# Ordering of the tensor engine's expert-count product against readers of its shared PSUM bank, in a hand-synchronised adaLN block with attention and routed experts

A Trainium2 kernel in raw Bass, reviewed for correctness before it was run.

## The reference

~~~python
import numpy as np
import jax
import jax.numpy as jnp
def _softmax(x, axis=-1):
    return jax.nn.softmax(x, axis=axis)
def _gelu(x):
    return jax.nn.gelu(x, approximate=True)
def _silu(x):
    return jax.nn.silu(x)
def _sigmoid(x):
    return jax.nn.sigmoid(x)
def _layernorm(x, axis=-1, eps=1e-05):
    m = jnp.mean(x, axis=axis, keepdims=True)
    v = jnp.var(x, axis=axis, keepdims=True)
    return (x - m) / jnp.sqrt(v + eps)
def _scatter_add(tgt, idx, src, axis=0):
    return tgt.at[idx].add(src)
def _segment_sum(src, seg, n):
    return jax.ops.segment_sum(src, seg, n)
kernel_name = 'mk_adaln_d1_jaxref_r8_3dc76e'
def setup_inputs(seed: int=0):
    np.random.seed(seed)
    _w = jnp.asarray
    def _L0_attn_setup():
        import jax, jax.numpy as jnp
        import numpy as np
        B, L, H = (8, 256, 128)
        MASK_IDENTITY = True
        key = jax.random.key(seed)
        ks = jax.random.split(key, 7)
        s = 1.0 / np.sqrt(H)
        return {'x': jax.random.normal(ks[0], (B, L, H), dtype=jnp.float32), 'Wq': jax.random.uniform(ks[1], (H, H), jnp.float32, -s, s), 'bq': jax.random.uniform(ks[2], (H,), jnp.float32, -s, s), 'Wk': jax.random.uniform(ks[3], (H, H), jnp.float32, -s, s), 'bk': jax.random.uniform(ks[4], (H,), jnp.float32, -s, s), 'Wv': jax.random.uniform(ks[5], (H, H), jnp.float32, -s, s), 'bv': jax.random.uniform(ks[6], (H,), jnp.float32, -s, s)}
    _L0_attn_in = _L0_attn_setup()
    def _L0_ffn_setup():
        import jax, jax.numpy as jnp
        import numpy as np
        H = 128
        I = 256
        E = 8
        B, S = (2, 512)
        EPS = 1e-05
        INIT = 0.02
        def _layernorm(x, w, b):
            mu = jnp.mean(x, axis=-1, keepdims=True)
            var = jnp.mean(jnp.square(x - mu), axis=-1, keepdims=True)
            return (x - mu) * jax.lax.rsqrt(var + EPS) * w + b
        key = jax.random.key(seed)
        ks = jax.random.split(key, 9)
        return {'hidden_states': jax.random.normal(ks[0], (B, S, H), jnp.float32), 'ln_w': jnp.ones((H,), jnp.float32), 'ln_b': jnp.zeros((H,), jnp.float32), 'router_w': jax.random.normal(ks[1], (H, E), jnp.float32) * INIT, 'gate_w': jax.random.normal(ks[2], (E, H, I), jnp.float32) * INIT, 'up_w': jax.random.normal(ks[3], (E, H, I), jnp.float32) * INIT, 'down_w': jax.random.normal(ks[4], (E, I, H), jnp.float32) * INIT, 'sh_gate': jax.random.normal(ks[5], (H, I), jnp.float32) * INIT, 'sh_up': jax.random.normal(ks[6], (H, I), jnp.float32) * INIT, 'sh_down': jax.random.normal(ks[7], (I, H), jnp.float32) * INIT}
    _L0_ffn_in = _L0_ffn_setup()
    _L0_c = _w((lambda *s: np.random.randn(*s).astype(np.float32) * 0.05)(4, 128))
    _L0_wmod = _w((lambda *s: np.random.randn(*s).astype(np.float32) * 0.05)(128, 6 * 128) * 128 ** (-0.5))
    _d = {'L0_attn_x': _L0_attn_in['x'], 'L0_attn_Wq': _L0_attn_in['Wq'], 'L0_attn_bq': _L0_attn_in['bq'], 'L0_attn_Wk': _L0_attn_in['Wk'], 'L0_attn_bk': _L0_attn_in['bk'], 'L0_attn_Wv': _L0_attn_in['Wv'], 'L0_attn_bv': _L0_attn_in['bv'], 'L0_ffn_ln_w': _L0_ffn_in['ln_w'], 'L0_ffn_ln_b': _L0_ffn_in['ln_b'], 'L0_ffn_router_w': _L0_ffn_in['router_w'], 'L0_ffn_gate_w': _L0_ffn_in['gate_w'], 'L0_ffn_up_w': _L0_ffn_in['up_w'], 'L0_ffn_down_w': _L0_ffn_in['down_w'], 'L0_ffn_sh_gate': _L0_ffn_in['sh_gate'], 'L0_ffn_sh_up': _L0_ffn_in['sh_up'], 'L0_ffn_sh_down': _L0_ffn_in['sh_down'], 'L0_c': _L0_c, 'L0_wmod': _L0_wmod}
    _x0 = _d['L0_attn_x']
    _d['L0_attn_x'] = jax.random.normal(jax.random.fold_in(jax.random.key(seed), 1), (4, 512, 128), dtype=_x0.dtype)
    del _x0
    return _d
def reference(L0_attn_x, L0_attn_Wq, L0_attn_bq, L0_attn_Wk, L0_attn_bk, L0_attn_Wv, L0_attn_bv, L0_ffn_ln_w, L0_ffn_ln_b, L0_ffn_router_w, L0_ffn_gate_w, L0_ffn_up_w, L0_ffn_down_w, L0_ffn_sh_gate, L0_ffn_sh_up, L0_ffn_sh_down, L0_c, L0_wmod):
    def _L0_attn_ref(x, Wq, bq, Wk, bk, Wv, bv):
        import jax, jax.numpy as jnp
        import numpy as np
        B, L, H = (8, 256, 128)
        MASK_IDENTITY = True
        q = jnp.einsum('blh,oh->blo', x, Wq) + bq
        k = jnp.einsum('blh,oh->blo', x, Wk) + bk
        v = jnp.einsum('blh,oh->blo', x, Wv) + bv
        hidden = q.shape[-1]
        attn = jnp.einsum('blh,bmh->blm', q / hidden, k)
        if MASK_IDENTITY:
            mask_value = -jnp.finfo(attn.dtype).max
            eye = jnp.eye(attn.shape[-1], dtype=bool)
            attn = jnp.where(eye[None, :, :], mask_value, attn)
        attn = jax.nn.softmax(attn, axis=-1)
        return jnp.einsum('blm,bmh->blh', attn, v)
    def _L0_ffn_ref(hidden_states, ln_w, ln_b, router_w, gate_w, up_w, down_w, sh_gate, sh_up, sh_down):
        import jax, jax.numpy as jnp
        import numpy as np
        H = 128
        I = 256
        E = 8
        B, S = (2, 512)
        EPS = 1e-05
        INIT = 0.02
        def _layernorm(x, w, b):
            mu = jnp.mean(x, axis=-1, keepdims=True)
            var = jnp.mean(jnp.square(x - mu), axis=-1, keepdims=True)
            return (x - mu) * jax.lax.rsqrt(var + EPS) * w + b
        b, s, h = hidden_states.shape
        normed = _layernorm(hidden_states, ln_w, ln_b)
        xf = normed.reshape(-1, h)
        logits = xf @ router_w
        top_idx = jnp.argmax(logits, axis=-1)
        top_score = jax.nn.sigmoid(jnp.max(logits, axis=-1))
        def body(acc, ew):
            g, u, d, e = ew
            w = jnp.where(top_idx == e, top_score, 0.0)[:, None]
            xe = xf * w
            hmid = jax.nn.silu(xe @ g) * (xe @ u)
            return (acc + hmid @ d, None)
        routed, _ = jax.lax.scan(body, jnp.zeros_like(xf), (gate_w, up_w, down_w, jnp.arange(E)))
        shared = jax.nn.silu(xf @ sh_gate) * (xf @ sh_up) @ sh_down
        moe_out = (routed + shared).reshape(b, s, h)
        return hidden_states + moe_out
    x = L0_attn_x
    mod = (_silu(L0_c) @ L0_wmod).reshape(L0_c.shape[0], 6, 1, -1)
    sa, ca, ga, sb, cb, gb = (mod[:, 0], mod[:, 1], mod[:, 2], mod[:, 3], mod[:, 4], mod[:, 5])
    ga = (2 * (ga >= 0) - 1) * jnp.maximum(jnp.abs(ga), 0.25)
    gb = (2 * (gb >= 0) - 1) * jnp.maximum(jnp.abs(gb), 0.25)
    h = _layernorm(x, axis=-1) * (1 + ca) + sa
    x = x + ga * _L0_attn_ref(h, L0_attn_Wq, L0_attn_bq, L0_attn_Wk, L0_attn_bk, L0_attn_Wv, L0_attn_bv)
    h = _layernorm(x, axis=-1) * (1 + cb) + sb
    x = x + gb * _L0_ffn_ref(h, L0_ffn_ln_w, L0_ffn_ln_b, L0_ffn_router_w, L0_ffn_gate_w, L0_ffn_up_w, L0_ffn_down_w, L0_ffn_sh_gate, L0_ffn_sh_up, L0_ffn_sh_down)
    return x
_drawn_inputs = setup_inputs
def setup_inputs(seed=0):
    import zlib
    import numpy as np
    out = dict(_drawn_inputs(seed))
    spreads = {'L0_ffn_ln_w': (1.0, 0.6), 'L0_ffn_ln_b': (0.0, 0.8)}
    factors = {'L0_attn_Wq': 8.0,
     'L0_attn_bq': 8.0,
     'L0_attn_Wk': 8.0,
     'L0_attn_bk': 8.0,
     'L0_attn_Wv': 8.0,
     'L0_attn_bv': 4.284,
     'L0_ffn_router_w': 8.0,
     'L0_ffn_gate_w': 8.0,
     'L0_ffn_up_w': 8.0,
     'L0_ffn_down_w': 8.0,
     'L0_ffn_sh_gate': 8.0,
     'L0_ffn_sh_up': 8.0,
     'L0_ffn_sh_down': 8.0}
    for name, (base, spread) in spreads.items():
        noise = np.random.default_rng([zlib.crc32(name.encode()), seed]).standard_normal(out[name].shape)
        drawn = base * np.exp(spread * noise) if base else spread * noise
        out[name] = jnp.asarray(drawn.astype(out[name].dtype))
    for name, factor in factors.items():
        out[name] = (out[name] * factor).astype(out[name].dtype)
    return out
~~~

## The kernel before

This version failed with a data race:

~~~text
PsumBankConflict: PSUM bank conflict (core 0): DVE READ(M1) and the earlier PE WRITE(M1) both use PSUM bank 7, partitions 0-31, and nothing orders them: the earlier instruction is PE instruction #269 and engine DVE is only synchronized with PE instructions through #268. Two engines may not access one 2048-byte PSUM bank within the same 32-partition quadrant at the same time, reads included and whether or not their bytes overlap (here partitions 0-127 on PE and 0-127 on DVE): the bank is one single-ported RAM per partition and the hardware does not arbitrate. On trn2 the NEFF runs to completion and NRT reports TRAINIUM_NC_ERROR_TYPE_PSUM_COLLISION (NRT_EXEC_COMPLETED_WITH_ERR, code 1004), a colliding read can return corrupted data and a colliding Activation or DVE write is mostly dropped; measured for every pairing of a PE write, an Activation read or write and a DVE read or write in one block, clean across quadrants and across banks. Order the two with a semaphore wait, or put them on different banks. (neuron-cc's scheduler fences such pairs, in a pass concourse does not run; Tile serializes the accesses to each PSUM bank.)
Prior Instruction I-2223 :  PE Matmult wait:S[seen_done]>=4 out=[dt.float32@M1_set+128:[[512, 128], [1, 8]]] in=[dt.bfloat16@seen_set+32:[[40, 128], [1, 8]], dt.bfloat16@ones_b_set:[[128, 128], [1, 128]]] start_tensor_calc=True stop_tensor_calc=True tile_size=(128, 128) tile_position=(0, 0)  update:S[cnt_up]++1
[cut]
~~~

Parts that the change does not touch are left out, as marked.

~~~python
from contextlib import ExitStack
import concourse.bass as bass
from concourse import mybir
F32 = mybir.dt.float32
BF16 = mybir.dt.bfloat16
I32 = mybir.dt.int32
ALU = mybir.AluOpType
ACT = mybir.ActivationFunctionType
AX_X = mybir.AxisListType.X
P = 128
B = 4
L = 512
H = 128
T = L // P
NT = B * T
E = 8
I = 256
IC = I // P
NS = NT + E - 1
ZW = H + 1
EPS = 1e-5
LOWEST = -3.3895313892515355e38
RSQRT_MAGIC = float(0x5F3759DF)
SKIP = 4096.0
# ... lines 25 to 35 left out
def adaln_block(nc, x, vecs, bv, wmod, wqkv, router_w, w_gu, w_down, sh_gu, sh_down, out):
    z_rows = nc.dram_tensor("z_rows", [B * L, ZW], F32).ap()
    y_rows = nc.dram_tensor("y_rows", [B * L, H], F32).ap()
    ctx = ExitStack()
    with ctx:
        def sb(name, shape, dt=F32):
            return ctx.enter_context(nc.sbuf_tensor(name, shape, dt))
        def bank(name):
            return ctx.enter_context(nc.psum_tensor(name, [P, 512], F32))
        def sem(name):
            return ctx.enter_context(nc.semaphore(name))
# ... lines 47 to 164 left out
        S = [bank("S0"), bank("S1")]
        PT = [bank("PT0"), bank("PT1")]
        O = [bank("O0"), bank("O1")]
        M = [bank("M0"), bank("M1")]
# ... lines 169 to 192 left out
        hot_done, hotb_done, seen_sum, seen_done = sem("hot_done"), sem("hotb_done"), sem("seen_sum"), sem("seen_done")
        rank_up, rank_read, rmod_done, rowhot_done = sem("rank_up"), sem("rank_read"), sem("rmod_done"), sem("rowhot_done")
        z_stored = sem("z_stored")
        cnt_up, cnt_read, sval_done, table_up, table_read = sem("cnt_up"), sem("cnt_read"), sem("sval_done"), sem("table_up"), sem("table_read")
# ... lines 197 to 428 left out
        def _(dve):
# ... lines 430 to 522 left out
            def ranks(b):
                dve.wait_ge(rank_up, b + 1)
                dve.tensor_tensor(tiles(rank_of, b), tiles(onehot, b), M[1][:, 64:64 + T * E].rearrange("p (t e) -> p t e", t=T),
                                  ALU.mult).then_inc(rank_read, 1)
                dve.wait_ge(rank_read, b + 1)
                small.chain(dve.tensor_reduce(tiles(rank, b), tiles(rank_of, b), AX_X, ALU.add))
                small.chain(dve.tensor_copy(tiles(rank_i, b), tiles(rank, b)))
# ... lines 530 to 645 left out
                shared_out(b)
            for s in range(NS + 2):
                if s < NS:
                    dve.wait_ge(xs_up, s + 1)
                    if s >= 2:
                        dve.wait_ge(gu_up, s - 1)
                    dve.tensor_scalar(xsT[:, s % 2, :], M[s % 2][:, 0:P], cols[:, 2:3], cols[:, 3:4], ALU.mult,
                                      ALU.add).then_inc(xs_done, 1)
                if 1 <= s <= NS:
                    k = s - 1
                    dve.wait_ge(ss_done, k + 1)
                    if k >= 2:
                        dve.wait_ge(ht_up, k - 1)
                    dve.scalar_tensor_tensor(out=sl_hid[:, k % 2, :], in0=S[k % 2][:, I:2 * I], scalar=zg[:, k, H:H + 1],
                                             in1=sl_silu[:, k % 2, :], op0=ALU.mult, op1=ALU.mult).then_inc(sh_done, 1)
                if s >= 2:
                    k = s - 2
                    dve.wait_ge(y_up, k + 1)
                    dve.tensor_copy(y_sl[:, k, :], O[k % 2][:, 0:H]).then_inc(y_done, 1)
            for b in range(B):
                dve.wait_ge(ld_y[b], 16)
                dve.tensor_tensor(tiles(gy, b), tiles(y_tok, b), over(bc[:, b, 0:1, :], [P, T, H]), ALU.mult).then_inc(gy_done, 1)
                dve.wait_ge(gy_done, b + 1)
                dve.tensor_tensor(tiles(o_sb, b), tiles(gy, b), tiles(base, b), ALU.add).then_inc(o_done, 1)
        @block.tensor
        def _(pe):
            def transposes(dst, src_of, count):
                for t in range(count):
                    last = pe.transpose(dst[:, t * P:(t + 1) * P], src_of(t), ident[:, :])
                return last
            def rows_T(b):
                pe.wait_ge(norm_done, T * (b + 1))
                if b >= 3:
                    pe.wait_ge(xfT_done, b - 2)
                elif b >= 1:
                    pe.wait_ge(wv_done, b)
                else:
                    pe.wait_ge(cols_done, 1)
                transposes(M[0], lambda t: normed[:, t, :], T).then_inc(nT_up, 1)
            def q_product(b):
                pe.wait_ge(hT_done, b + 1)
                if b >= 3:
                    pe.wait_ge(rank_read, b - 2)
                elif b >= 1:
                    pe.wait_ge(v_done, b)
                else:
                    pe.wait_ge(modc_done, 2)
                pe.matmul(M[1][:, :], wqkv_sb[:, 0, :], hT[:, :], start=True, stop=True).then_inc(q_up, 1)
            def k_product(b):
                pe.matmul(M[0][:, :], wqkv_sb[:, 1, :], hT[:, :], start=True, stop=True).then_inc(k_up, 1)
            def broadcasts(b):
                if b == 0:
                    pe.wait_ge(modr_done, 4)
                    pe.wait_ge(c_done, 16)
                pe.wait_ge(qT_done, b + 1)
                pe.matmul(M[1][:, :], pick_b[:, b, :], mod_rows[:, 1:5, :], start=True, stop=True).then_inc(row_up, 1)
                pe.wait_ge(kT_done, b + 1)
                pe.matmul(M[0][:, 0:H], pick_b[:, b, :], mod_rows[:, 0, :], start=True, stop=True).then_inc(ga_up, 1)
            def v_product(b):
                pe.wait_ge(wv_done, b + 1)
                pe.wait_ge(bc_done, b + 1)
                for t in range(T):
                    last = pe.matmul(M[1][:, t * H:(t + 1) * H], hT[:, t * P:(t + 1) * P], wv_ga[:, b, :], start=True, stop=True)
                last.then_inc(v_up, 1)
            def scores(n):
                b, t = n // T, n % T
                if t == 0:
                    pe.wait_ge(kT_done, b + 1)
                    pe.wait_ge(qT_done, b + 1)
                if n == 0:
                    pe.wait_ge(c_done, 4)
                if n >= 2:
                    pe.wait_ge(p_done, n - 1)
                pe.matmul(S[n % 2][:, :], qT[:, t * P:(t + 1) * P], kT[:, :], start=True, stop=False)
                pe.matmul(S[n % 2][:, t * P:(t + 1) * P], ident_b[:, :], mask_diag[:, :], start=False, stop=True).then_inc(s_up, 1)
            def probs_up(n):
                pe.wait_ge(p_done, n + 1)
                if n >= 2:
                    pe.wait_ge(pT_done, n - 1)
                transposes(PT[n % 2], lambda k: probs[:, n % 2, k * P:(k + 1) * P], T).then_inc(pT_up, 1)
            def attend(n):
                pe.wait_ge(pT_done, n + 1)
                if n % T == 0:
                    pe.wait_ge(v_done, n // T + 1)
                if n >= 2:
                    pe.wait_ge(x1_done, n - 1)
                for k in range(T):
                    last = pe.matmul(O[n % 2][:, 0:H], probsT[:, n % 2, k * P:(k + 1) * P], v_sb[:, n // T % 2, k, :], start=(k == 0), stop=(k == T - 1))
                last.then_inc(o_up, 1)
            def z_T(b):
                pe.wait_ge(z_done, T * (b + 1))
                if b + 2 < B:
                    pe.wait_ge(wv_done, b + 3)
                elif b >= 1:
                    pe.wait_ge(xfT_done, b)
                transposes(M[0], lambda t: zw[:, T * b + t, 0:H], T).then_inc(zT_up, 1)
            def logits(b):
                pe.wait_ge(xfT_done, b + 1)
                if b == 0:
                    pe.wait_ge(ld_router, 16)
                if b + 2 < B:
                    pe.wait_ge(v_done, b + 3)
                elif b >= 1:
                    pe.wait_ge(rank_read, b)
                for t in range(T):
                    last = pe.matmul(M[1][:, t * E:(t + 1) * E], xfT[:, b, t * P:(t + 1) * P], router_sb[:, :], start=True, stop=True)
                last.then_inc(lg_up, 1)
            def rank_product(b):
                pe.wait_ge(hotb_done, b + 1)
                pe.wait_ge(exp_done, b + 1)
                pe.wait_ge(lg_read, b + 1)
                if b >= 1:
                    pe.wait_ge(seen_done, b)
                r = M[1][:, 64:64 + T * E].rearrange("p (t e) -> p t e", t=T)
                pe.matmul(r, before[:, :], tiles(onehot_b, b), start=True, stop=False)
                for t in range(T - 1):
                    pe.matmul(r[:, t + 1:T, :], ones_b[:, :], over(onehot_b[:, T * b + t:T * b + t + 1, :], [P, T - 1 - t, E]),
                              start=False, stop=False)
                pe.matmul(r, ones_b[:, :], over(seen[:, b:b + 1, :], [P, T, E]), start=False, stop=True).then_inc(rank_up, 1)
            def shared_in(b):
                if b == 0:
                    pe.wait_ge(ld_sh_gu, 16)
                for c in range(IC):
                    k = IC * b + c
                    if b >= 1:
                        pe.wait_ge(shsilu_done, k - 1)
                    else:
                        pe.wait_ge(p_done, NT)
                    pe.matmul(S[c][:, :], sh_gu_sb[:, c * P:(c + 1) * P], xfT[:, b, :], start=True, stop=True).then_inc(shg_up, 1)
                    if b >= 1:
                        pe.wait_ge(shhid_done, k - 1)
                    else:
                        pe.wait_ge(pT_done, NT)
                    pe.matmul(PT[c][:, :], sh_gu_sb[:, I + c * P:I + (c + 1) * P], xfT[:, b, :], start=True, stop=True).then_inc(shu_up, 1)
            def shared_out(b):
                pe.wait_ge(shhid_done, IC * (b + 1))
                pe.wait_ge(shd_done, b + 1)
                if b >= 1:
                    pe.wait_ge(base_done, b)
                else:
                    pe.wait_ge(x1_done, NT)
                for t in range(T):
                    for c in range(IC):
                        last = pe.matmul(O[1][:, t * H:(t + 1) * H], sh_hid[:, c, t * P:(t + 1) * P], sh_down_gb[:, b, c, :],
                                         start=(c == 0), stop=(c == IC - 1))
                last.then_inc(shd_up, 1)
            pe.wait_ge(ld_vec, 16)
            pe.wait_ge(c_done, 1)
            pe.transpose(M[0][:, 0:8], vec_rows[:, :], ident[0:8, 0:8]).then_inc(vec_up, 1)
            pe.wait_ge(silu_done, 1)
            pe.wait_ge(ld_wmod, 16)
            for j in range(2):
                last = pe.matmul(M[1][:, j * B:(j + 1) * B], wmod_sb[:, j * H:(j + 1) * H], silu_c[:, :], start=True, stop=True)
            last.then_inc(modc_up, 1)
            pe.matmul(PT[0][0:B, :], silu_c[:, :], wmod_sb[:, 2 * H:6 * H], start=True, stop=True).then_inc(modr_up, 1)
            rows_T(0)
            pe.wait_ge(ld_wqkv, 16)
            q_product(0)
            k_product(0)
            broadcasts(0)
            v_product(0)
            scores(0)
            scores(1)
            for b in range(B):
                n = T * b
                nxt = b + 1 < B
                probs_up(n)
                scores(n + 2)
                if b == 0:
                    pe.wait_ge(modr_raw, 1)
                attend(n)
                probs_up(n + 1)
                scores(n + 3)
                attend(n + 1)
                if nxt:
                    rows_T(b + 1)
                probs_up(n + 2)
                attend(n + 2)
                if nxt:
                    q_product(b + 1)
                    k_product(b + 1)
                probs_up(n + 3)
                if nxt:
                    broadcasts(b + 1)
                    v_product(b + 1)
                attend(n + 3)
                if nxt:
                    scores(n + T)
                if b >= 1:
                    z_T(b - 1)
                if nxt:
                    scores(n + T + 1)
                if b >= 1:
                    logits(b - 1)
                    rank_product(b - 1)
            shared_in(0)
            z_T(B - 1)
            logits(B - 1)
            rank_product(B - 1)
            pe.wait_ge(seen_done, B)
            pe.matmul(M[1][:, 128:128 + E], ones_b[:, :], seen[:, B, :], start=True, stop=True, skip_group_check=True).then_inc(cnt_up, 1)
            pe.wait_ge(sval_done, 3)
            pe.wait_ge(rowhot_done, NT)
            pe.wait_ge(x1_done, NT)
            for n in range(NT):
                last = pe.matmul(O[0][:, 0:3 * NS], row_hot[:, n, :], slot_val[:, n, :, :].rearrange("p j s -> p (j s)"),
                                 start=(n == 0), stop=(n == NT - 1))
            last.then_inc(table_up, 1)
            shared_out(0)
            for b in range(1, B):
                shared_in(b)
                shared_out(b)
            pe.wait_ge(sexp_done, 1)
            pe.wait_ge(ld_gu, 16)
            pe.wait_ge(ld_down, 16)
            expert = [None] * NS
            def slot_T(s):
                pe.wait_ge(gathered[s], 16)
                if s >= 2:
                    pe.wait_ge(xs_done, s - 1)
                else:
                    pe.wait_ge(cnt_read, 1)
                pe.transpose(M[s % 2][:, 0:P], zg[:, s, 0:H], ident[:, :]).then_inc(xs_up, 1)
            def slot_in(s):
                expert[s] = pe.value_load(slot_exp_i[0:1, s:s + 1], min_val=0, max_val=E - 1)
                pe.wait_ge(xs_done, s + 1)
                if s >= 2:
                    pe.wait_ge(sh_done, s - 1)
                else:
                    pe.wait_ge(shsilu_done, IC * B)
                pe.matmul(S[s % 2][:, :], xsT[:, s % 2, :], w_gu_sb[:, bass.ds(expert[s] * (2 * I), 2 * I)],
                          start=True, stop=True).then_inc(gu_up, 1)
            def slot_hid_T(s):
                pe.wait_ge(sh_done, s + 1)
                if s >= 2:
                    pe.wait_ge(ht_done, s - 1)
                transposes(PT[s % 2], lambda c: sl_hid[:, s % 2, c * P:(c + 1) * P], IC).then_inc(ht_up, 1)
            def slot_out(s):
                pe.wait_ge(ht_done, s + 1)
                if s >= 2:
                    pe.wait_ge(y_done, s - 1)
                else:
                    pe.wait_ge(base_done, B)
                for c in range(IC):
                    last = pe.matmul(O[s % 2][:, 0:H], sl_hidT[:, s % 2, c, :],
                                     w_down_sb[:, bass.ds(expert[s] * (IC * H) + c * H, H)], start=(c == 0), stop=(c == IC - 1))
                last.then_inc(y_up, 1)
            slot_T(0)
            for s in range(NS + 2):
                if s + 1 < NS:
                    slot_T(s + 1)
                if s < NS:
                    slot_in(s)
                if s >= 2:
                    slot_out(s - 2)
                if 1 <= s <= NS:
                    slot_hid_T(s - 1)
def kernel(**inputs):
    import numpy as np
    import concourse.bacc as bacc
    from concourse.bass_utils import run_bass_kernel_spmd
    a = {k.removeprefix("L0_"): np.asarray(v) for k, v in inputs.items()}
    side_by_side = lambda g, u, axis: np.concatenate([g, u], axis=axis)
    arrays = {
        "x": a["attn_x"].reshape(B * L, H),
        "vecs": np.concatenate([np.stack([a["attn_bq"], a["attn_bk"], a["ffn_ln_w"], a["ffn_ln_b"]]), a["c"]]),
        "bv": a["attn_bv"],
        "wmod": a["wmod"],
        "wqkv": np.stack([a["attn_Wq"].T, a["attn_Wk"].T, a["attn_Wv"].T], axis=1),
        "router_w": a["ffn_router_w"],
        "w_gu": side_by_side(a["ffn_gate_w"], a["ffn_up_w"], 2).transpose(1, 0, 2).reshape(H, E * 2 * I),
        "w_down": a["ffn_down_w"].reshape(E, IC, P, H).transpose(2, 0, 1, 3).reshape(P, E * IC * H),
        "sh_gu": side_by_side(a["ffn_sh_gate"], a["ffn_sh_up"], 1),
        "sh_down": a["ffn_sh_down"].reshape(IC, P, H).transpose(1, 0, 2),
    }
    arrays = {f"in_{k}": np.ascontiguousarray(v) for k, v in arrays.items()}
    nc = bacc.Bacc("TRN2", target_bir_lowering=False, num_devices=1)
    args = [nc.dram_tensor(k, v.shape, mybir.dt.from_np(v.dtype), kind="ExternalInput").ap() for k, v in arrays.items()]
    out = nc.dram_tensor("out_0", (B, L, H), F32, kind="ExternalOutput").ap()
    adaln_block(nc, *args, out)
    r = run_bass_kernel_spmd(nc, [arrays], core_ids=[0])
    return r.results[0]["out_0"]
~~~

## The change

The kernel runs an adaLN attention block and then a top-1 expert FFN, with explicit semaphores between the engines. The routing stage puts logits, token ranks and per-expert counts into different columns of PSUM bank `M[1]`. The change makes the tensor engine wait until the last batch's ranks have been read from that bank before it issues the product that totals the tokens per expert. The two engines then take turns on the bank.

~~~diff
--- before.py
+++ after.py
@@ -842,8 +842,9 @@
             z_T(B - 1)
             logits(B - 1)
             rank_product(B - 1)
             pe.wait_ge(seen_done, B)
+            pe.wait_ge(rank_read, B)
             pe.matmul(M[1][:, 128:128 + E], ones_b[:, :], seen[:, B, :], start=True, stop=True, skip_group_check=True).then_inc(cnt_up, 1)
             pe.wait_ge(sval_done, 3)
             pe.wait_ge(rowhot_done, NT)
             pe.wait_ge(x1_done, NT)
~~~

## The check

The check is the build for the chip, then a run in the instruction-level simulator with its race detector on. The run must end, and the outputs must be finite and agree with the reference within bounds. The ways it can end:

A. it passes
B. a data race: two accesses to the same memory (SBUF, PSUM or DRAM) that nothing orders, a PSUM bank conflict among them
C. a semaphore race: a wait that different increments can meet, or an increment or clear that is not ordered with a wait and can change what the wait sees
D. deadlock or hang: instructions wait on each other for ever, whether the build finds the cycle, the simulator stops, or the run times out
E. NaN or inf turns up in an output or on the way
F. wrong values: finite, but they differ from the reference by more than the check allows
G. a read of memory that was never written or still holds another tile's data, or an access out of bounds
H. the build refuses the kernel: no space, an operand or instruction that the hardware rules do not allow, or a check of the builder such as low-precision accumulation
I. the chip stops the program with an error

## The review, before the run

**The changed place.** `rank_product(3)` writes `M[1]` columns 64–95 and raises `rank_up` to 4. DVE answers in `ranks(3)` with a `tensor_tensor` that reads those columns and increments `rank_read`. The count product writes columns 128–135 of the same bank. Disjoint columns do not help, because the Trainium skill's PSUM page says two engines collide per bank and quadrant, not per address.

The old wait, `seen_done >= 4`, follows the one-hot sums and says nothing about the rank read. The report fits this: DVE was ordered only through PE #268, just before the count product #269.

**Does the new wait cover the read?** The increment sits on the reading instruction itself, so it fires at completion. `ranks(b)` is the only visible source of `rank_read`, one increment per batch and four in all. `rank_read >= B` therefore means all four reads are finished. The later `tensor_reduce` and `tensor_copy` in `ranks` touch only SBUF. One producer in program order leaves no ambiguous wait.

**Can it deadlock?** `ranks(3)` needs `rank_up >= 4`, which PE issues before the new wait. DVE would have to wait, before that read, for something PE does at or after the count product. In the failing run DVE reached the read ordered only through #268, so it had not waited on `cnt_up`, `table_up` or anything derived from them. No cycle.

**Other users of `M[1]`.**
- `logits(2)` and `logits(3)` wait for `rank_read` 2 and 3. Earlier ones wait for `v_done` 3 and 4. Safe.
- `rank_product` waits for `lg_read`, `exp_done` and `hotb_done` at b+1, so the logit readers are done. Safe.
- `q_product(3)` waits for `rank_read >= 1`, and only `rank_product(0)` precedes it. Safe.
- `slot_T(1)` waits for `cnt_read >= 1`; later slots wait for `xs_done >= s-1`. Safe if `cnt_read` is raised by the last count reader.

**Accumulation.** The rank group opens with `start=True` over all 32 columns, adds three partial products and one full one, then stops. The count product's `start=True` clears bits over the whole bank, but the rank group is closed and read by then.

**`M[0]`.** `z_T(3)` waits for `xfT_done >= 3`. `logits(3)` waits for `xfT_done >= 4` before `slot_T(0)` writes. Safe.

**`S` and `PT`.** `shared_in(0)` waits for `p_done` and `pT_done` at 16. For b≥1, k-1 matches the use two products back. `slot_in(0)` and `slot_in(1)` wait for `shsilu_done >= 8`. `shared_out(3)` waited for `shhid_done >= 8` before `PT` is reused. Safe.

**`O`.** The table product uses 3·23 = 69 columns of `O[0]` after `x1_done >= 16`. `slot_out(0)` has no direct `table_read` wait. placeholder `shared_out(b)` for b≥1 and `slot_out(1)` are ordered by `base_done`, `shared_out(0)` by `x1_done`.

**Slot pipeline.** At step s PE runs `slot_T(s+1)`, `slot_in(s)`, `slot_out(s-2)`, `slot_hid_T(s-1)`. DVE runs xs(s), hid(s-1), y(s-2). Each two-deep buffer waits for the count two slots back: `xs_done >= s-1`, `sh_done >= s-1`, `ht_done >= s-1`, `y_done >= s-1`. No circular wait appears in the visible code.

**Shapes.** 2048 tokens in 128-row slots over 8 experts need at most 16+7 = 23 slots, which is `NS`. Per-partition counts in `seen` stay at or below 16, exact in bf16.

**Numerics.** A near-tied argmax could flip for a few tokens, and a flip changes that token's expert output. This is a modest risk.

**Least trusted place.** The earlier run stopped at the rank read, so the later count read, table read, gathers, slots and scatter are not vouched for by it. Much of that code is hidden. The indirect order behind `slot_out(0)` on `O[0]` and the padded rows of `zg` deserve the closest look.

Chances: A 0.67, B 0.12, C 0.03, D 0.04, E 0.02, F 0.08, G 0.02, H 0.01, I 0.01.

Forecast: A.

## The result

The version passed the check.

## Why

**The count product and the rank read.** The two runs decide this one. The only difference between them is `pe.wait_ge(rank_read, B)`. Without it the race detector reported that "DVE READ(M1) and the earlier PE WRITE(M1) both use PSUM bank 7".

The PE write it printed starts at `M1_set+128`, covers 8 columns, waits on `S[seen_done]>=4` and updates `cnt_up`. That is the count product. Its columns 128–135 do not overlap the rank columns 64–95, and the message says overlap does not matter.

The DVE instruction itself is cut from the report. It was ordered "through #268", one before the count product. That fits the read in `ranks(3)`, which waits for `rank_up` at 4. A reader of the counts that waited on `cnt_up` would have been ordered through #269.

**Why this wait closes it.** `rank_read` is raised by the `tensor_tensor` that reads `M[1]`, once per `ranks(b)`. The calls of `ranks` are left out; with one call per batch there are four increments, so `rank_read >= 4` means all four reads have finished. The old wait, `pe.wait_ge(seen_done, B)`, concerns another result and did not cover the read.

**Small slips (not run).**
- `rank_read, B - 1` would add nothing. `logits(3)` has already waited for `rank_read` at 3, so the conflict would stay.
- `B + 1` would never be met if `ranks` is called once per batch, as its argument suggests: the visible code raises `rank_read` once per call.
- The wait placed after the matmul would order nothing that matters here.

**No circular wait.** PE issues `rank_product(B - 1)` before the new wait, and that product raises `rank_up` to 4. DVE's `ranks(3)` needs nothing that PE does later, because in the failing run it reached the read without being ordered behind #269. The run that ended confirms it.

**The other turns on `M[1]`.** `logits(2)` and `logits(3)` wait for `rank_read` at 2 and 3. `q_product(3)` runs in trip b=2, when only `rank_product(0)` has been issued, and waits for `rank_read` at 1. After the count product, `slot_T(0)` and `slot_T(1)` wait for `cnt_read` at 1, and later slots for `xs_done >= s - 1`. Whether a slot transpose into `M[1]` could meet the count read without the `cnt_read` wait depends on lines left out: PE also waits for `sval_done`, `sexp_done` and `gathered[s]` before it, and these may follow from the counts (not run).

**`S`, `PT` and `O` after the table.** In `shared_in`, k-1 is the count that covers the use two products back: k=2 waits for 1, k=3 for 2. `slot_in(0)` and `slot_in(1)` wait for `shsilu_done` at 8. `shared_out(3)` has waited for `shhid_done` at 8 before `slot_hid_T` reuses `PT`. From s=2 on, `slot_out(s)` waits for `y_done >= s - 1`, the reader two slots back; the first two wait for `base_done` at 4.

**What the evidence does not settle.** The pass shows that the detector found no unordered pair in what followed the old stop, but the lines behind several of those orders are left out. One is what orders `slot_out(0)` on `O[0]` after the table read. Another is the padded rows of `zg`; the instructions that raise `lg_read` and `exp_done`, before the old stop, are left out too. The margin by which the results and the argmax agree with the reference is not printed.

## On a chip

The Trainium skill's page on ScalarE activation LUTs reports `exp` off by up to 165 ULP, and no run on a chip is shown. How near any token's router choice is to a tie is not shown either.

## The review in hindsight

The forecast was right. Two steps decided it. The first was that the increment "sits on the reading instruction itself", counted to four in all against `rank_read >= B`. The second was using the failing run's "ordered only through #268" to show that DVE does not depend on the count product, which removed the deadlock without the missing lines.

One flaw is real. The review calls `rank_product` safe because it waits for `lg_read`, `exp_done` and `hotb_done`, "so the logit readers are done". The instructions that raise those semaphores are left out, so this rested on their names and should have been marked as unproven, as was done for `cnt_read`. The pass is consistent with that reading but does not show the lines.

Naming the indirect order behind `slot_out(0)` as the least trusted place was sound. The earlier run had stopped before it, so no run then shown covered it.

## What to carry to other kernels

When small products share a PSUM bank, list every access of the bank by another engine, reads and writes, disjoint columns included; check that each new write waits for the completion of those that come before it and that those that come after wait for the write. After adding such a wait, check at least three things: the increment comes only once the read is complete, as it does when it sits on the reading instruction, the target is a count that is reached only when the last of the reads to be covered is done and exceeds what that engine has already waited for, and the reader needs nothing issued after the wait. A race report that stops a run says little about the code behind it, so review that part afresh.
